# A change to a kernel

A Trainium2 kernel in Tile for eight cores. Each change is traced through the code before it is run; then its result is given, and at the end why.

## The inputs

From the reference program:

~~~python
kernel_name = 'mk_vit_tower_postln_d1_tok_img512_r4_294afb'
~~~

The reference program's inputs, by name, type and shape, before any split over the cores:

~~~text
x: bfloat16 [64, 3, 224, 224]
L0_tok_conv_w: bfloat16 [128, 3, 16, 16]
L0_tok_conv_b: bfloat16 [128]
L0_tok_cls_token: bfloat16 [1, 1, 128]
L0_tok_pos_emb: bfloat16 [1, 197, 128]
L0_tok_ln_f: bfloat16 [128]
L0_tok_ln1_0: bfloat16 [128]
L0_tok_qkv_0: bfloat16 [384, 128]
L0_tok_wo_0: bfloat16 [128, 128]
L0_tok_ln2_0: bfloat16 [128]
L0_tok_gate_0: bfloat16 [344, 128]
L0_tok_up_0: bfloat16 [344, 128]
L0_tok_down_0: bfloat16 [128, 344]
L0_tok_ln1_1: bfloat16 [128]
L0_tok_qkv_1: bfloat16 [384, 128]
L0_tok_wo_1: bfloat16 [128, 128]
L0_tok_ln2_1: bfloat16 [128]
L0_tok_gate_1: bfloat16 [344, 128]
L0_tok_up_1: bfloat16 [344, 128]
L0_tok_down_1: bfloat16 [128, 344]
L0_attn_Wq: bfloat16 [8, 16]
L0_attn_Wk: bfloat16 [8, 16]
L0_attn_Wv: bfloat16 [8, 16, 16]
L0_attn_Wm: bfloat16 [128, 128]
L0_ffn_ln_g: bfloat16 [128]
L0_ffn_ln_b: bfloat16 [128]
L0_ffn_w_r: bfloat16 [8, 128]
L0_ffn_b_r: bfloat16 [8]
L0_ffn_W1: bfloat16 [8, 128, 512]
L0_ffn_b1: bfloat16 [8, 512]
L0_ffn_W2: bfloat16 [8, 512, 128]
L0_ffn_b2: bfloat16 [8, 128]
~~~

## The kernel

This version passes the check below.

~~~python
import ml_dtypes
import numpy as np
import concourse.bass as bass
from concourse import mybir
F32 = mybir.dt.float32
BF = mybir.dt.bfloat16
ALU = mybir.AluOpType
ACTF = mybir.ActivationFunctionType
AX = mybir.AxisListType
NPAIR = 4
T = 198
TP = 2 * T
TH = T // 2
FT = [(0, 128), (128, 128), (256, 88)]
def input_shard_spec():
    return {"x": (("core_a", "core_b", "hbm"), None, None, None)}
def _bf(a):
    return np.asarray(a, np.float32).astype(ml_dtypes.bfloat16)
def _consts():
    p = np.arange(128)
    h, r = p // 16, p % 16
    bd = (h[:, None] == h[None, :]).astype(np.float32)
    rq = 0.5 * np.isin(r, [0, 1, 2, 7, 8, 9, 3, 4]).astype(np.float32)
    rk = 0.5 * np.isin(r, [0, 1, 2, 7, 8, 9, 5, 6]).astype(np.float32)
    m = np.arange(128)
    pad = [((p[:, None] == 64 * g + 16 * (m // 32)[None] + (m % 32)[None]) & ((m % 32) < 16)[None]).astype(np.float32) for g in range(2)]
    sel = (p[:, None] == 32 * np.arange(4)[None] + 16).astype(np.float32)
    cb = np.concatenate([np.eye(128), np.ones((128, 128)), bd, bd * rq[None], bd * rk[None], *pad, sel], 1)
    cf = np.zeros((128, 16), np.float32)
    cf[:, 0] = (p >= 58) & (p < 127)
    cf[:, 1] = np.isin(r, [0, 1, 2, 7, 8, 9])
    cf[:, 2] = np.where(np.isin(r, [3, 4, 5, 6]), -1.0, 0)
    cf[:, 3] = np.where(np.isin(r, [2, 9, 4]), -1.0, 0)
    cf[:, 4] = np.where(np.isin(r, [1, 8, 6]), -1.0, 0)
    cf[:, 5] = np.isin(r, [5, 6])
    for i in range(2):
        cf[:, 6 + 2 * i] = h % 2 == i
        cf[:, 7 + 2 * i] = np.isin(r, [3, 4]) & (h % 2 == i)
    cf = np.concatenate([cf, np.eye(128), np.full((128, 4), -0.5), 2 * np.eye(128)], 1).astype(np.float32)
    return _bf(cb), cf
class K:
    def __init__(self, tc, ins, outs):
        self.tc, self.nc, self.outs = tc, tc.nc, [o[:] for o in outs]
        self.ins = {k: v[:] for k, v in ins.items()}
    def setup(self):
        nc, ins = self.nc, self.ins
        W = self.W
        cb, cf = _consts()
        self.cb = W.tile([128, 900], BF, name="cb")
        self.cf = W.tile([128, 276], F32, name="cf")
        nc.sync.dma_start(out=self.cb[:], in_=nc.inline_tensor(cb, "kc_cb")[:])
        self.ident = self.cb[:, 0:128]
        self.ones = self.cb[:, 128:256]
        self.bd = self.cb[:, 256:384]
        self.pad = [self.cb[:, 640:768], self.cb[:, 768:896]]
        self.sel = self.cb[:, 896:900]
        self.identf = self.cf[:, 16:144]
        self.nhalf = self.cf[:, 144:148]
        self.ident2 = self.cf[:, 148:276]
        cw2 = self.sb([128, 16, 2, 64], BF, "hid", 3)
        nc.vector.memset(cw2[:].rearrange("p a b c -> p (a b c)"), 0.0)
        vec = W.tile([48, 128], BF, name="vecraw")
        nc.gpsimd.memset(vec[:], 0.0)
        self.xt = {}
        cw = self.sb([128, 768], BF, "cwraw", 1)
        nc.scalar.dma_start(out=cw[:], in_=ins["L0_tok_conv_w"].rearrange("d c p q -> d (c p q)"))
        self.load_x(0)
        nc.sync.dma_start(out=self.cf[:], in_=nc.inline_tensor(cf, "kc_cf")[:])
        for i, n in enumerate(["L0_tok_conv_b", "L0_tok_cls_token", "L0_tok_ln1_0", "L0_tok_ln2_0"]):
            src = ins[n][0] if n == "L0_tok_cls_token" else ins[n].rearrange("(o d) -> o d", o=1)
            nc.scalar.dma_start(out=vec[i : i + 1, :], in_=src)
        pe = self.sb([128, 2, 128], BF, "peraw", 1)
        nc.scalar.dma_start(out=pe[:, 0], in_=ins["L0_tok_pos_emb"][0, 0:128])
        nc.scalar.dma_start(out=pe[0:69, 1], in_=ins["L0_tok_pos_emb"][0, 128:197])
        self.raw0 = self.load_layer(0, nc.scalar)
        self.load_x(1)
        for j in range(2):
            nc.vector.tensor_copy(cw2[:, :, j, 0:48], cw[:].rearrange("d (k q) -> d q k", q=16))
        self.cw = W.tile([128, 16, 128], BF, name="cwT")
        for g in range(2):
            ps = self.pm([128, 1024], BF)
            for i in range(8):
                nc.tensor.transpose(ps[:, 128 * i : 128 * i + 128], cw2[:, 8 * g + i].rearrange("d a b -> d (a b)"), self.ident)
            dst = self.cw[:, 8 * g : 8 * g + 8].rearrange("p a b -> p (a b)")
            nc.vector.tensor_copy(dst, ps[:])
        self.vec = W.tile([128, 48], F32, name="vec")
        self.load_vec(vec[0:16], slice(0, 4))
        ps = self.pm([128, 1024], BF)
        nc.tensor.transpose(ps[:, 0:128], pe[:, 0], self.ident)
        nc.tensor.transpose(ps[:, 128:197], pe[0:69, 1], self.ident[0:69, 0:69])
        self.pos = W.tile([128, T], F32, name="pos")
        nc.vector.tensor_scalar(self.pos[:, 1:197], ps[:, 1:197], self.vec[:, 0:1], None, ALU.add)
        nc.vector.tensor_scalar(self.pos[:, 0:1], ps[:, 0:1], self.vec[:, 1:2], None, ALU.add)
        nc.vector.tensor_copy(self.pos[:, 197:198], self.pos[:, 0:1])
        self.va = []
        for i in range(6):
            t = W.tile([128, 2, 8, 32], BF, name=f"va{i}")
            nc.vector.memset(t[:, 0, :, 16:32], 1.0)
            nc.vector.tensor_copy(t[:, 1, :, 16:32], self.cf[:, 0:1].unsqueeze(2).to_broadcast([128, 8, 16]))
            self.va.append(t)
        self.nva = 0
        self.rc = W.tile([128, 24, 16], BF, name="rcall")
        self.nrc = 0
        self.cm = None
        self.m4 = W.tile([128, 2], F32, name="m4")
        nc.vector.memset(self.m4[:], 1.0)
        nc.vector.tensor_copy(self.m4[:, 1:2], self.cf[:, 0:1])
    def load_vec(self, raw, rows):
        ps = self.pm([128, 1024], BF)
        n = raw.shape[0]
        self.nc.tensor.transpose(ps[:, 0:n], raw, self.ident[0:n, 0:n])
        self.nc.vector.tensor_copy(self.vec[:, rows], ps[:, rows.start % 16 : rows.start % 16 + rows.stop - rows.start])
    def setup_late(self):
        nc, ins, W = self.nc, self.ins, self.W
        vec = W.tile([48, 128], BF, name="vecraw2")
        nc.gpsimd.memset(vec[:], 0.0)
        for i, n in enumerate(["L0_tok_ln1_1", "L0_tok_ln2_1", "L0_ffn_ln_g", "L0_ffn_ln_b", "L0_attn_Wq", "L0_attn_Wk"]):
            src = ins[n].rearrange("h d -> (h d)") if "attn" in n else ins[n]
            nc.sync.dma_start(out=vec[i : i + 1, :], in_=src.rearrange("(o d) -> o d", o=1))
        nc.sync.dma_start(out=vec[16:48, :], in_=ins["L0_ffn_b1"].rearrange("e (f d) -> (e f) d", d=128))
        raw1 = self.load_layer(1, nc.sync)
        wv = W.tile([128, 16], BF, name="wvraw")
        nc.sync.dma_start(out=wv[:], in_=ins["L0_attn_Wv"].rearrange("h d e -> (h d) e"))
        wm = W.tile([128, 128], BF, name="wmraw")
        nc.sync.dma_start(out=wm[:], in_=ins["L0_attn_Wm"])
        nc.sync.dma_start(out=vec[6:7, :], in_=ins["L0_tok_ln_f"].rearrange("(o d) -> o d", o=1))
        return vec, raw1, wv, wm
    def setup_late2(self, vec, raw1, wv, wm):
        nc, W = self.nc, self.W
        ps = self.pm([128, 1024], BF)
        nc.tensor.transpose(ps[:, 0:48], vec[:], self.ident[0:48, 0:48])
        nc.vector.tensor_copy(self.vec[:, 4:11], ps[:, 0:7])
        self.lnd = W.tile([128, 128], F32, name="lnd")
        nc.gpsimd.tensor_scalar(self.lnd[:], self.identf, self.vec[:, 10:11], 1.0, ALU.mult, ALU.mult)
        nc.vector.tensor_copy(self.vec[:, 16:48], ps[:, 16:48])
        yield
        yield from self.layer_weights_gen(1, raw1)
        yield
        self.awv = W.tile([128, 128], BF, name="awv")
        nc.gpsimd.tensor_tensor(
            self.awv[:].rearrange("p (h e) -> p h e", e=16),
            self.bd.rearrange("p (h e) -> p h e", e=16),
            wv[:].unsqueeze(1).to_broadcast([128, 8, 16]),
            ALU.mult,
        )
        aqk = W.tile([128, 2, 128], BF, name="aqk")
        self.awq, self.awk = aqk[:, 0], aqk[:, 1]
        nc.gpsimd.tensor_scalar(self.awq, self.cb[:, 384:512], self.vec[:, 8:9], None, ALU.mult)
        nc.gpsimd.tensor_scalar(self.awk, self.cb[:, 512:640], self.vec[:, 9:10], None, ALU.mult)
        self.awm = W.tile([128, 2, 128], BF, name="awm")
        self.pad_heads(self.awm, wm[:])
    def setup_experts(self):
        nc, ins, W = self.nc, self.ins, self.W
        self.w1 = W.tile([128, 8, 512], BF, name="w1")
        nc.sync.dma_start(out=self.w1[:], in_=ins["L0_ffn_W1"].rearrange("e d f -> d e f"))
        self.w2 = W.tile([128, 8, 4, 128], BF, name="w2")
        nc.sync.dma_start(out=self.w2[:], in_=ins["L0_ffn_W2"].rearrange("e (t f) d -> f e t d", f=128))
        wr = W.tile([8, 128], BF, name="wrraw")
        nc.sync.dma_start(out=wr[:], in_=ins["L0_ffn_w_r"])
        ps = self.pm([128, 1024], BF)
        nc.tensor.transpose(ps[:, 0:8], wr[:], self.ident[0:8, 0:8])
        self.wr = W.tile([128, 8], BF, name="wr")
        nc.vector.tensor_copy(self.wr[:], ps[:, 0:8])
        self.br = W.tile([128, 8], BF, name="br")
        nc.sync.dma_start(out=self.br[:], in_=ins["L0_ffn_b_r"].partition_broadcast(128))
        self.b2 = W.tile([8, 128], BF, name="b2")
        nc.sync.dma_start(out=self.b2[:], in_=ins["L0_ffn_b2"])
    def load_x(self, pr):
        nc, ins = self.nc, self.ins
        t = self.sb([128, 14, 224], BF, "hid", 3)
        self.xt[pr] = t
        for j in range(2):
            for c in range(3):
                eng = (nc.sync, nc.scalar, nc.gpsimd)[(c + j) % 3] if pr == 0 else nc.sync
                eng.dma_start(
                    out=t[64 * j + 16 * c : 64 * j + 16 * c + 16],
                    in_=ins["x"][2 * pr + j, c].rearrange("(h p) w -> p h w", p=16),
                )
    def load_x_at(self, i):
        t = self.sb([128, 14, 224], BF, "hid", 3)
        self.xt[0] = t
        for j in range(2):
            for c in range(3):
                self.nc.sync.dma_start(
                    out=t[64 * j + 16 * c : 64 * j + 16 * c + 16],
                    in_=self.ins["x"][bass.ds(2 * i + j, 1), c].rearrange("o (h p) w -> p (o h) w", p=16),
                )
    def load_layer(self, l, eng):
        ins = self.ins
        q = self.sb([128, 3, 128], BF, "qkvraw", 1)
        eng.dma_start(out=q[:], in_=ins[f"L0_tok_qkv_{l}"].rearrange("(a p) d -> p a d", p=128))
        wo = self.sb([128, 128], BF, "woraw", 1)
        eng.dma_start(out=wo[:], in_=ins[f"L0_tok_wo_{l}"])
        gu = self.sb([128, 2, 3, 128], BF, "guraw", 1)
        for i, n in enumerate(["gate", "up"]):
            w = ins[f"L0_tok_{n}_{l}"]
            eng.dma_start(out=gu[:, i, 0:2], in_=w[0:256].rearrange("(a p) d -> p a d", p=128))
            eng.dma_start(out=gu[0:88, i, 2], in_=w[256:344])
        dn = self.sb([128, 344], BF, "dnraw", 1)
        eng.dma_start(out=dn[:], in_=ins[f"L0_tok_down_{l}"])
        return q, wo, gu, dn
    def layer_weights_gen(self, l, raw):
        nc, W = self.nc, self.W
        q, wo, gu, dn = raw
        ln1 = self.vec[:, 2 + 2 * l : 3 + 2 * l]
        ln2 = self.vec[:, 3 + 2 * l : 4 + 2 * l]
        r = {}
        r["q"] = W.tile([128, 128], BF, name=f"wq{l}")
        r["v"] = W.tile([128, 128], BF, name=f"wv{l}")
        r["ke"] = W.tile([128, 128], BF, name=f"wke{l}")
        r["ko"] = W.tile([128, 128], BF, name=f"wko{l}")
        r["o"] = W.tile([128, 2, 128], BF, name=f"wo{l}")
        wot = self.sb([128, 128], BF, "wot", 1)
        r["d"] = W.tile([128, 3, 128], BF, name=f"wd{l}")
        r["gu"] = W.tile([128, 2, 344], BF, name=f"wgu{l}")
        self.wl.append(r)
        def scaled(out, in_, sc):
            if l == 0:
                nc.scalar.activation(out, in_, ACTF.Copy, scale=sc)
            else:
                nc.vector.tensor_scalar(out, in_, sc, None, ALU.mult)
        for n in ("ke", "ko"):
            nc.vector.memset(r[n][:], 0.0)
        ps = self.pm([128, 1024], BF)
        for i in range(3):
            nc.tensor.transpose(ps[:, 128 * i : 128 * i + 128], q[:, i], self.ident)
        nc.vector.tensor_scalar(r["q"][:], ps[:, 0:128], ln1, None, ALU.mult)
        nc.vector.tensor_scalar(r["v"][:], ps[:, 256:384], ln1, None, ALU.mult)
        for n, o in (("ke", 0), ("ko", 1)):
            nc.vector.tensor_scalar(
                r[n][:].rearrange("p (h d) -> p h d", d=16)[:, o::2, :],
                ps[:, 128:256].rearrange("p (h d) -> p h d", d=16)[:, o::2, :],
                ln1, None, ALU.mult,
            )
        yield
        ps = self.pm([128, 1024], BF)
        nc.tensor.transpose(ps[:, 384:512], wo[:], self.ident)
        for i in range(3):
            w = FT[i][1]
            nc.tensor.transpose(ps[0:w, 512 + 128 * i : 640 + 128 * i], dn[:, FT[i][0] : FT[i][0] + w], self.ident)
        nc.vector.tensor_copy(wot[:], ps[:, 384:512])
        for i in range(3):
            w = FT[i][1]
            scaled(r["d"][0:w, i], ps[0:w, 512 + 128 * i : 640 + 128 * i], 0.5)
        yield
        self.pad_heads(r["o"], wot[:])
        ps = self.pm([128, 1024], BF)
        for i in range(2):
            for a in range(3):
                w = FT[a][1]
                nc.tensor.transpose(ps[:, 384 * i + 128 * a : 384 * i + 128 * a + w], gu[0:w, i, a], self.ident[0:w, 0:w])
        for i in range(2):
            scaled(r["gu"][:, i], ps[:, 384 * i : 384 * i + 344], ln2)
    def pad_heads(self, dst, w):
        ps = self.pm([128, 512], F32)
        for g in range(2):
            self.nc.tensor.matmul(ps[:, 128 * g : 128 * g + 128], lhsT=self.pad[g], rhs=w, start=True, stop=True)
        self.nc.vector.tensor_copy(dst[:].rearrange("p a b -> p (a b)"), ps[:, 0:256])
    def pm(self, shape, dt):
        return self.P.tile(shape, dt, tag="m", name="pm")
    def sb(self, shape, dt, tag, bufs=2):
        return self.S.tile(shape, dt, tag=tag, name=tag, bufs=bufs)
    @staticmethod
    def tok(i):
        o = (i // 2) * T + (i % 2) * 70
        return slice(o, o + 128)
    @staticmethod
    def tok2(i):
        o = (i // 2) * T + (i % 2) * TH
        return slice(o, o + TH)
    def embed(self, pr):
        nc = self.nc
        xs = [self.sb([128, T], F32, f"x{2 * pr + j}", 1) for j in range(2)]
        xt = self.xt[pr][:].rearrange("p h (w q) -> p h w q", q=16)
        ps = [self.pm([128, 512], F32) for _ in range(2)]
        for q in range(16):
            for j in range(2):
                sl = slice(64 * j, 64 * j + 48)
                nc.tensor.matmul(ps[j][:, 0:196], lhsT=self.cw[sl, q], rhs=xt[sl, :, :, q], start=(q == 0), stop=(q == 15))
        yield 9
        for j in range(2):
            nc.vector.tensor_tensor(xs[j][:, 1:197], ps[j][:, 0:196], self.pos[:, 1:197], ALU.add)
            nc.vector.tensor_copy(xs[j][:, 0:198:197], self.pos[:, 0:198:197])
            self.xs[2 * pr + j] = xs[j]
            self.sq[2 * pr + j] = self.square(xs[j], nc.vector)
    def square(self, x, eng=None):
        sq = self.sb([128, T], BF, "sq", 6)
        (eng or self.nc.gpsimd).tensor_tensor(sq[:], x[:], x[:], ALU.mult)
        return sq
    def shared(self):
        if self.cm is None:
            self.cm = self.pm([128, 512], F32)
        return self.cm
    def rms_cols(self, sq, split=False, o=456, dt=F32):
        nc = self.nc
        cm = self.shared()
        ms = cm[:, o : o + 2]
        n = TH if split else 128
        for i in range(2):
            lhsT = sq[:, i:T:2] if split else sq[:, self.tok(i)]
            nc.tensor.matmul(ms[0:n, i : i + 1], lhsT=lhsT, rhs=self.ones[:, 0:1], start=True, stop=True)
        yield 1.3
        ve = self.sb([128, 2], F32, "ve", 8)
        nc.vector.tensor_scalar(ve[0:n], ms[0:n], 1.0 / 128, 1e-6, ALU.mult, ALU.add)
        r = self.sb([128, 2], dt, "rr" if dt == F32 else "rb", 8)
        with nc.allow_low_precision(reason="the scale feeds a bf16 product"):
            nc.gpsimd.tensor_tensor(r[0:n], ve[0:n], self.nhalf[0:n, 0:2], ALU.pow)
        return r
    def norm_a(self, sq, o=456):
        return self.rms_cols(sq, o=o, dt=BF)
    def norm_b(self, x, r):
        nc = self.nc
        bc = self.shared()[:, 256:454]
        for i, (t0, t1) in enumerate(((0, 128), (128, 198))):
            nc.tensor.matmul(
                bc[:, t0:t1], lhsT=r[:, i : i + 1].to_broadcast([128, 128]), rhs=self.ident[:, 128 - (t1 - t0) : 128], start=True, stop=True
            )
        yield 1.5
        h = self.sb([128, T], BF, "h", 6)
        nc.vector.tensor_tensor(h[:], x[:], bc, ALU.mult)
        return h
    def vmm(self, hT, wv, ps):
        for i in range(2):
            self.nc.tensor.matmul(ps[:, 256 + 128 * i : 384 + 128 * i], lhsT=hT[:, self.tok(i)], rhs=wv, start=True, stop=True)
    def vaug(self, ps):
        va = self.va[self.nva % 6]
        self.nva += 1
        self.nc.vector.tensor_tensor(
            va[:, :, :, 0:16],
            ps[:, 256:512].rearrange("p (a h d) -> p a h d", a=2, d=16),
            self.m4[:].unsqueeze(2).unsqueeze(3).to_broadcast([128, 2, 8, 16]),
            ALU.mult,
        )
        return va
    def scores(self, k, q, scale):
        nc = self.nc
        st = [self.P.tile([128, 2, 512], F32, tag="s", name="s", bufs=2) for _ in range(2)]
        for j in range(2):
            for g in range(4):
                sl = slice(32 * g, 32 * g + 32)
                nc.tensor.matmul(st[g // 2][:, g % 2, T * j : T * j + T], lhsT=k[sl, self.tok(j)], rhs=q[sl, 0:T], start=True, stop=True)
        ps = []
        for s in st:
            p = self.sb([128, 2, TP], BF, "p", 8)
            nc.scalar.activation(p[:], s[:, :, 0:TP], ACTF.Exp, scale=scale)
            ps.append(p)
        return ps
    def scores_max(self, k, q, scale):
        nc = self.nc
        ps = [self.sb([128, 2, TP], BF, "p", 8) for _ in range(2)]
        for g in range(4):
            sl = slice(32 * g, 32 * g + 32)
            for i in range(2):
                s = self.P.tile([128, 2, 512], F32, tag="s", name="s", bufs=2)[:, 0, 0:T]
                nc.tensor.matmul(s, lhsT=q[sl, self.tok(i)], rhs=k[sl, 0:T], start=True, stop=True)
                mx = self.sb([128, 2], F32, "ve", 8)
                nc.vector.tensor_reduce(mx[:, 0:1], s, AX.X, ALU.max)
                nc.vector.tensor_scalar(mx[:, 1:2], mx[:, 0:1], -scale, None, ALU.mult)
                e = self.sb([128, T], BF, "h", 6)
                nc.scalar.activation(e[:], s, ACTF.Exp, scale=scale, bias=mx[:, 1:2])
                tp = self.pm([128, 1024], BF)
                for j in range(2):
                    nc.tensor.transpose(tp[:, 128 * j : 128 * j + 128], e[:, self.tok(j)], self.ident)
                for j in range(2):
                    if i == 0:
                        dst, src = slice(T * j, T * j + 128), slice(128 * j, 128 * j + 128)
                    else:
                        dst, src = slice(T * j + 128, T * j + T), slice(128 * j + 58, 128 * j + 128)
                    nc.vector.tensor_copy(ps[g // 2][:, g % 2, dst], tp[:, src])
        return ps
    def pv(self, pt, va, on_act):
        nc = self.nc
        o = self.P.tile([128, 512], F32, tag="o", name="o", bufs=1)
        for g in range(2):
            for j in range(2):
                for c in range(4):
                    h = 4 * g + c
                    nc.tensor.matmul(
                        o[32 * c : 32 * c + 32, T * g : T * g + T],
                        lhsT=va[:, j, h, :],
                        rhs=pt[h % 2][h // 4][:, h // 2 % 2, T * j : T * j + T],
                        start=(j == 0), stop=(j == 1),
                    )
        raw = self.sb([128, TP], BF, "raw", 3)
        if on_act:
            nc.scalar.copy(raw[:], o[:, 0:TP])
        else:
            nc.vector.tensor_copy(raw[:], o[:, 0:TP])
        yield 5
        for i in range(2):
            for g in range(2):
                nc.tensor.matmul(
                    o[:, 400 + 8 * i + 4 * g : 404 + 8 * i + 4 * g],
                    lhsT=raw[:, T * g + 70 * i : T * g + 70 * i + 128], rhs=self.sel, start=True, stop=True,
                )
        rc = self.rc[:, self.nrc]
        self.nrc += 1
        with nc.allow_low_precision(reason="softmax scale feeds a bf16 matmul"):
            nc.vector.reciprocal(rc, o[:, 400:416])
        return o, raw, rc
    def pv_scale(self, o, raw, rc):
        nc = self.nc
        for g in range(2):
            for i, (t0, t1) in enumerate(((0, 128), (128, 198))):
                for c in range(4):
                    nc.tensor.matmul(
                        o[32 * c : 32 * c + 32, T * g + t0 : T * g + t1],
                        lhsT=rc[:, 8 * i + 4 * g + c : 8 * i + 4 * g + c + 1].to_broadcast([128, 32]),
                        rhs=self.ident[:, 128 - (t1 - t0) : 128],
                        start=True, stop=True,
                    )
        oT = self.sb([128, 2, T], BF, "oT", 4)
        nc.vector.tensor_tensor(oT[:].rearrange("p a t -> p (a t)"), raw[:], o[:, 0:TP], ALU.mult)
        return oT
    def qke(self, h, w):
        nc = self.nc
        ps = self.pm([128, 512], F32)
        nc.tensor.matmul(ps[:, 0:T], lhsT=w["q"][:], rhs=h[:], start=True, stop=True)
        nc.tensor.matmul(ps[:, T:TP], lhsT=w["ke"][:], rhs=h[:], start=True, stop=True)
        qk = self.sb([128, TP], BF, "q", 6)
        nc.scalar.copy(qk[:], ps[:, 0:TP])
        return qk
    def kov(self, h, w):
        nc = self.nc
        ps = self.pm([128, 512], F32)
        nc.tensor.matmul(ps[:, 0:T], lhsT=w["ko"][:], rhs=h[:], start=True, stop=True)
        self.vmm(h, w["v"][:], ps)
        ko = self.sb([128, T], BF, "ko", 6)
        nc.scalar.copy(ko[:], ps[:, 0:T])
        return ko, self.vaug(ps)
    def wo(self, x, w, oT):
        nc = self.nc
        ps = self.shared()
        for g in range(2):
            nc.tensor.matmul(ps[:, 0:T], lhsT=w["o"][:, g], rhs=oT[:, g], start=(g == 0), stop=(g == 1))
        yield 1.4
        nc.vector.tensor_tensor(x[:], x[:], ps[:, 0:T], ALU.add)
        return self.square(x)
    def glu1(self, w, h):
        nc = self.nc
        a = self.sb([128, 3, T], BF, "a", 4)
        pg = self.pm([128, 512], F32)
        for i in range(2):
            nc.tensor.matmul(pg[:, T * i : T * i + T], lhsT=w["gu"][:, 0, FT[i][0] : FT[i][0] + 128], rhs=h[:], start=True, stop=True)
        th = self.sb([128, TP], BF, "th", 3)
        nc.scalar.activation(th[:], pg[:, 0:TP], ACTF.Tanh, scale=0.5)
        t1 = self.sb([128, TP], BF, "t1", 3)
        nc.vector.scalar_tensor_tensor(t1[:], th[:], 1.0, pg[:, 0:TP], ALU.add, ALU.mult)
        yield 5
        pu = self.pm([128, 512], F32)
        for i in range(2):
            nc.tensor.matmul(pu[:, T * i : T * i + T], lhsT=w["gu"][:, 1, FT[i][0] : FT[i][0] + 128], rhs=h[:], start=True, stop=True)
        nc.vector.tensor_tensor(a[:, 0:2].rearrange("p a t -> p (a t)"), t1[:], pu[:, 0:TP], ALU.mult)
        return a
    def glu2(self, w, h, a):
        nc = self.nc
        pg = self.pm([128, 512], F32)
        for i in range(2):
            nc.tensor.matmul(pg[0:88, T * i : T * i + T], lhsT=w["gu"][:, i, 256:344], rhs=h[:], start=True, stop=True)
        th = self.sb([128, TP], BF, "th", 3)
        nc.scalar.activation(th[0:88, 0:T], pg[0:88, 0:T], ACTF.Tanh, scale=0.5)
        t1 = self.sb([128, TP], BF, "t1", 3)
        nc.vector.scalar_tensor_tensor(t1[0:88, 0:T], th[0:88, 0:T], 1.0, pg[0:88, 0:T], ALU.add, ALU.mult)
        nc.vector.tensor_tensor(a[0:88, 2], t1[0:88, 0:T], pg[0:88, T:TP], ALU.mult)
    def down(self, x, w, a):
        nc = self.nc
        ps = self.shared()
        for i, (f0, fw) in enumerate(FT):
            nc.tensor.matmul(ps[:, 0:T], lhsT=w["d"][0:fw, i], rhs=a[0:fw, i], start=(i == 0), stop=(i == 2))
        yield 1.4
        nc.vector.tensor_tensor(x[:], x[:], ps[:, 0:T], ALU.add)
        return self.square(x)
    def ln_stats(self, x4, n):
        nc = self.nc
        mv = self.sb([128, 4, 2], F32, "mv", 6)
        st = self.sb([128, 4, 6], F32, "st", 4)
        for i in range(n):
            nc.vector.bn_stats(st[0:TH, i], x4[:, i])
        for i in range(n):
            nc.vector.bn_aggr(mv[0:TH, i], st[0:TH, i])
        ve = self.sb([128, 4], F32, "ve", 8)
        nc.vector.tensor_scalar(ve[0:TH, 0:n].unsqueeze(2), mv[0:TH, 0:n, 1:2], 1e-5, None, ALU.add)
        r = self.sb([128, 4], F32, "lr", 8)
        nc.gpsimd.tensor_tensor(r[0:TH, 0:n], ve[0:TH, 0:n], self.nhalf[0:TH, 0:n], ALU.pow)
        return mv[0:TH], r[0:TH]
    def neg_mean(self, mv, r, n):
        nm = self.sb([128, 4], F32, "nm", 6)[0:TH]
        self.nc.vector.scalar_tensor_tensor(nm[:, 0:n].unsqueeze(2), mv[:, 0:n, 0:1], -1.0, r[:, 0:n].unsqueeze(2), ALU.mult, ALU.mult)
        return nm
    def trans2(self, x2):
        tp = self.pm([128, 1024], BF)[:, 0:200].rearrange("p (a t) -> p a t", a=2)
        for i in range(2):
            self.nc.tensor.transpose(tp[:, i, 0:TH], x2[:, i], self.ident[0:TH, 0:TH])
        return tp[:, :, 0:TH]
    def pre2a(self, sq):
        return (yield from self.rms_cols(sq, True))
    def pre2b(self, x, r):
        nc = self.nc
        ps = self.pm([128, 512], F32)
        for i in range(2):
            nc.tensor.matmul(ps[0:TH, 128 * i : 128 * i + 128], lhsT=x[:, i:T:2], rhs=self.lnd[:], start=True, stop=True)
        h0 = self.sb([128, 2, 128], F32, "h0", 9)[0:TH]
        for i in range(2):
            nc.scalar.activation(h0[:, i], ps[0:TH, 128 * i : 128 * i + 128], ACTF.Copy, scale=r[0:TH, i : i + 1])
        yield 6
        return h0, *self.ln_stats(h0, 2)
    def pre2c(self, h0, mv, rs):
        nc = self.nc
        nm = self.neg_mean(mv, rs, 2)
        xn = self.sb([128, 2, 128], BF, "xn", 4)[0:TH]
        for i in range(2):
            nc.gpsimd.tensor_scalar(xn[:, i], h0[:, i], rs[:, i : i + 1], nm[:, i : i + 1], ALU.mult, ALU.add)
        return xn
    def pre2d(self, xn):
        tp = self.trans2(xn)
        xT = self.sb([128, T], BF, "h", 6)
        self.nc.scalar.copy(xT[:].rearrange("p (a t) -> p a t", a=2), tp)
        return xT
    def pre2e(self, xT):
        nc = self.nc
        cf = self.cf
        ps = self.pm([128, 512], F32)
        nc.tensor.matmul(ps[:, 0:T], lhsT=self.awq, rhs=xT[:], start=True, stop=True)
        nc.tensor.matmul(ps[:, T:TP], lhsT=self.awk, rhs=xT[:], start=True, stop=True)
        w = self.sb([128, TP], F32, "qw", 2)
        nc.scalar.activation(w[:], ps[:, 0:TP], ACTF.Identity, scale=cf[:, 2:3], bias=cf[:, 1:2])
        v = self.sb([128, TP], F32, "qv", 2)
        nc.vector.tensor_tensor(v[:], w[:], ps[:, 0:TP], ALU.mult)
        hi = self.sb([128, TP], BF, "qhi", 2)
        nc.vector.tensor_copy(hi[:], v[:])
        yield 6
        pv = self.pm([128, 512], F32)
        self.vmm(xT, self.awv[:], pv)
        return hi, v, self.vaug(pv)
    def pre2f(self, hi, v, va):
        nc = self.nc
        cf = self.cf
        qk = self.sb([128, TP], BF, "q", 6)
        qf = self.sb([128, T], BF, "qf", 2)
        kf = self.sb([128, T], BF, "kf", 2)
        ko = self.sb([128, T], BF, "ko", 6)
        nc.vector.scalar_tensor_tensor(kf[:], hi[:, T:TP], cf[:, 4:5], v[:, T:TP], ALU.mult, ALU.add)
        nc.vector.scalar_tensor_tensor(qf[:], hi[:, 0:T], cf[:, 3:4], v[:, 0:T], ALU.mult, ALU.add)
        nc.vector.tensor_scalar(qk[:, 0:T], qf[:], cf[:, 5:6], None, ALU.add)
        nc.scalar.activation(qk[:, T:TP], kf[:], ACTF.Identity, scale=cf[:, 6:7], bias=cf[:, 7:8])
        nc.gpsimd.tensor_scalar(ko[:], kf[:], cf[:, 8:9], cf[:, 9:10], ALU.mult, ALU.add)
        return qk, ko, va
    def post2a(self, im, h0, oT):
        nc = self.nc
        pr, j = divmod(im, 2)
        if j == 0:
            self.h1[pr] = self.sb([128, 4, 128], F32, f"h1_{pr}", 1)[0:TH]
            self.hh[pr] = self.sb([128, TP], BF, f"hh{pr}", 1)
        ps = self.shared()
        for i in range(2):
            for g in range(2):
                nc.tensor.matmul(ps[0:TH, 128 * i : 128 * i + 128], lhsT=oT[:, g, self.tok2(i)], rhs=self.awm[:, g], start=(g == 0), stop=(g == 1))
        yield 1.4
        u = self.sb([128, 2, 128], F32, "u", 4)[0:TH]
        nc.vector.scalar_tensor_tensor(
            u.rearrange("p a b -> p (a b)"), h0.rearrange("p a b -> p (a b)"), 2.0, ps[0:TH, 0:256], ALU.mult, ALU.add
        )
        return u, *self.ln_stats(u, 2)
    def post2b(self, im, u, mv, r1):
        nc = self.nc
        pr, j = divmod(im, 2)
        h1 = self.h1[pr]
        nm = self.neg_mean(mv, r1, 2)
        for i in range(2):
            nc.gpsimd.tensor_scalar(h1[:, 2 * j + i], u[:, i], r1[:, i : i + 1], nm[:, i : i + 1], ALU.mult, ALU.add)
        t = self.sb([128, 2], F32, "t4", 4)[0:TH]
        nc.vector.tensor_tensor(t, r1[:, 0:2], r1[:, 0:2], ALU.mult)
        nc.vector.tensor_tensor(t.unsqueeze(2), t.unsqueeze(2), mv[:, 0:2, 1:2], ALU.mult)
        nc.vector.tensor_scalar(t, t, 1e-5, None, ALU.add)
        r2 = self.sb([128, 4], F32, "lr", 8)[0:TH]
        nc.gpsimd.tensor_tensor(r2[:, 0:2], t, self.nhalf[0:TH, 0:2], ALU.pow)
        return r2
    def post2c(self, im, r2):
        nc = self.nc
        pr, j = divmod(im, 2)
        hn = self.sb([128, 2, 128], BF, "xn", 4)[0:TH]
        for i in range(2):
            nc.scalar.activation(hn[:, i], self.h1[pr][:, 2 * j + i], ACTF.Copy, scale=r2[:, i : i + 1])
        return hn
    def post2d(self, im, hn):
        pr, j = divmod(im, 2)
        tp = self.trans2(hn)
        hh = self.hh[pr][:, T * j : T * j + T].rearrange("p (a t) -> p a t", a=2)
        self.nc.vector.tensor_scalar(hh, tp, self.vec[:, 6:7], self.vec[:, 7:8], ALU.mult, ALU.add)
    def gates(self, pr, h1, hh):
        nc = self.nc
        ps = self.pm([128, 512], F32)[0:TH]
        for i in range(4):
            nc.tensor.matmul(ps[:, 8 * i : 8 * i + 8], lhsT=hh[:, self.tok2(i)], rhs=self.wr[:], start=True, stop=True)
        lg = self.sb([128, 4, 8], F32, "lg")[0:TH]
        nc.vector.tensor_tensor(
            lg, ps[:, 0:32].rearrange("p (a e) -> p a e", e=8), self.br[0:TH].unsqueeze(1).to_broadcast([TH, 4, 8]), ALU.add
        )
        mx = self.sb([128, 4, 8], F32, "mx")[0:TH]
        for i in range(4):
            nc.vector.max(mx[:, i], lg[:, i])
        sm = self.sb([128, 4], F32, "sm")[0:TH]
        nc.vector.tensor_tensor(sm.unsqueeze(2), mx[:, :, 0:1], mx[:, :, 1:2], ALU.add)
        df = self.sb([128, 4, 8], F32, "df")[0:TH]
        nc.vector.scalar_tensor_tensor(df, lg, 2.0, sm.unsqueeze(2).to_broadcast([TH, 4, 8]), ALU.mult, ALU.subtract)
        yield
        th = self.sb([128, 4, 8], F32, "gth")[0:TH]
        nc.scalar.activation(th, df, ACTF.Tanh, scale=0.5)
        mk = self.sb([128, 4, 8], F32, "mk")[0:TH]
        nc.vector.tensor_tensor(mk, lg, mx[:, :, 1:2].to_broadcast([TH, 4, 8]), ALU.is_ge)
        nc.vector.tensor_scalar(th, th, 0.5, 0.5, ALU.mult, ALU.add)
        gt = self.sb([128, 4, 32], BF, "gt", 2)[0:TH]
        nc.vector.memset(gt, 0.0)
        nc.vector.tensor_tensor(gt[:, :, 0:8], th, mk, ALU.mult)
        yield
        tp = self.pm([128, 1024], BF)
        nc.tensor.transpose(tp[:, 0:TH], gt.rearrange("p a b -> p (a b)"), self.ident[0:TH, 0:TH])
        gT = self.sb([128, 128], BF, "gT")
        nc.vector.tensor_copy(gT[:, 0:TH], tp[:, 0:TH])
        self.gd[pr] = self.D.tile([8, TP], BF, name=f"gd{pr}")
        for i in range(4):
            nc.sync.dma_start(out=self.gd[pr][:, self.tok2(i)], in_=gT[32 * i : 32 * i + 8, 0:TH])
    def experts(self, prs, tags):
        tc, nc = self.tc, self.nc
        nb = len(prs)
        gf = self.sb([8, 2, TP], BF, "gf", 2)
        gbc = []
        for b, pr in enumerate(prs):
            t = self.sb([128, 8, TP], BF, "hid", 3)
            nc.sync.dma_start(out=t[:], in_=self.gd[pr].partition_broadcast(128))
            nc.sync.dma_start(out=gf[:, b], in_=self.gd[pr][:])
            gbc.append(t)
        yield False
        acc, hq, pend = [], [], []
        def mult():
            hd, e, f = hq.pop(0)
            hg = self.sb([128, 2, TP], BF, "hg", 5)
            if nb == 1:
                nc.vector.tensor_tensor(hg[:], hd[:], gbc[0][:, e].unsqueeze(1).to_broadcast([128, 2, TP]), ALU.mult)
            else:
                for b in range(2):
                    nc.vector.tensor_tensor(hg[:, b], hd[:, b], gbc[b][:, e], ALU.mult)
            pend.append((hg, e, f))
        def w2():
            hg, e, f = pend.pop(0)
            if not acc:
                acc.extend(self.P.tile([128, 512], F32, tag=t, name=t, bufs=1 if t == "o" else None) for t in tags)
                if nb == 1:
                    for i in range(4):
                        nc.tensor.matmul(
                            acc[0][0:TH, 128 * i : 128 * i + 128], lhsT=gf[:, 0, self.tok2(i)], rhs=self.b2[:], start=(i == 0), stop=False
                        )
            elif nb == 1 and f == 0 and e >= 4:
                i = e - 4
                nc.tensor.matmul(
                    acc[0][0:TH, 128 * i : 128 * i + 128], lhsT=self.ident2[0:TH, 0:TH], rhs=self.h1[prs[0]][:, i], start=False, stop=False
                )
            for b in range(2):
                if nb == 1:
                    for i in range(4):
                        nc.tensor.matmul(
                            acc[0][0:TH, 128 * i : 128 * i + 128], lhsT=hg[:, b, self.tok2(i)], rhs=self.w2[:, e, f + b],
                            start=False, stop=(e == 7 and f + b == 3 and i == 3),
                        )
                else:
                    nc.tensor.matmul(acc[b][:, 0:TP], lhsT=self.w2[:, e, f], rhs=hg[:, b], start=(e == 0 and f == 0), stop=False)
        for e in range(8):
            for f in range(0, 4, 3 - nb):
                s = self.P.tile([128, 2, 512], F32, tag="s", name="s", bufs=2)
                hd = self.sb([128, 2, TP], BF, "p", 8)
                for b in range(2):
                    fb = f + b if nb == 1 else f
                    nc.tensor.matmul(
                        s[:, b, 0:TP], lhsT=self.w1[:, e, 128 * fb : 128 * fb + 128], rhs=self.hh[prs[b % nb]][:], start=True, stop=True
                    )
                if nb == 1:
                    for b in range(2):
                        nc.scalar.activation(hd[:, b], s[:, b, 0:TP], ACTF.Gelu, bias=self.vec[:, 16 + 4 * e + f + b : 17 + 4 * e + f + b])
                else:
                    nc.scalar.activation(hd[:], s[:, :, 0:TP], ACTF.Gelu, bias=self.vec[:, 16 + 4 * e + f : 17 + 4 * e + f])
                hq.append((hd, e, f))
                if not self.hold:
                    for _ in range(min(2, len(hq))):
                        mult()
                    for _ in range(min(2, max(len(pend) - 2, 0))):
                        w2()
                yield e == 7 and f + 3 - nb >= 4
        while hq:
            mult()
        while pend:
            w2()
            yield True
        us = []
        if nb == 1:
            with tc.manual_schedule(engines={mybir.EngineType.DVE, mybir.EngineType.PE}):
                for j in range(2):
                    u = acc[0][0:TH, 256 * j : 256 * j + 256].rearrange("p (a b) -> p a b", a=2)
                    us.append((prs[0], j, u, *self.ln_stats(u, 2)))
                for pr, j, u, mv, r in us:
                    y = self.y[pr][0:TH, 2 * j : 2 * j + 2] if pr < NPAIR - 1 else self.ylast[j][0:TH]
                    if j == 1:
                        nm = self.neg_mean(mv, r, 2)
                    for i in range(2):
                        if j == 0:
                            nc.vector.tensor_scalar(y[:, i], u[:, i], mv[:, i, 0:1], r[:, i : i + 1], ALU.subtract, ALU.mult)
                        else:
                            nc.scalar.activation(y[:, i], u[:, i], ACTF.Identity, scale=r[:, i : i + 1], bias=nm[:, i : i + 1])
                    self.done(pr, j)
            return
        else:
            for b in range(nb):
                nc.tensor.matmul(acc[b][:, 0:TP], lhsT=self.b2[:], rhs=gf[:, b], start=False, stop=True)
            at = []
            for b in range(nb):
                t = self.sb([128, TP], F32, "qw", 2)
                (nc.vector.tensor_copy if b == 0 else nc.scalar.copy)(t[:], acc[b][:, 0:TP])
                at.append(t)
            yield True
            for b in range(nb):
                ps = self.pm([128, 512], F32)
                for i in range(4):
                    nc.tensor.transpose(ps[0:TH, 128 * i : 128 * i + 128], at[b][:, self.tok2(i)], self.identf)
                u = self.sb([128, 4, 128], F32, "uf", 2)[0:TH]
                h1 = self.h1[prs[b]]
                nc.vector.scalar_tensor_tensor(
                    u.rearrange("p a b -> p (a b)"), h1.rearrange("p a b -> p (a b)"), 2.0, ps[0:TH, 0:512], ALU.mult, ALU.add
                )
                us.append((prs[b], u, *self.ln_stats(u, 4)))
                yield True
        for pr, u, mv, r in us:
            nm = self.neg_mean(mv, r, 4)
            y = self.y[pr][0:TH]
            for i in range(4):
                if i % 2 == 0:
                    nc.vector.tensor_scalar(y[:, i], u[:, i], mv[:, i, 0:1], r[:, i : i + 1], ALU.subtract, ALU.mult)
                else:
                    nc.scalar.activation(y[:, i], u[:, i], ACTF.Identity, scale=r[:, i : i + 1], bias=nm[:, i : i + 1])
            self.done(pr, 1)
            yield True
    def softmax_flag(self):
        nc = self.nc
        rc = self.rc[:].rearrange("p a b -> p (a b)")
        ok = self.sb([128, 384], BF, "ok", 1)
        nc.vector.tensor_scalar(ok[:], rc, 1e30, None, ALU.is_le)
        nc.vector.scalar_tensor_tensor(ok[:], rc, 1e-30, ok[:], ALU.is_ge, ALU.mult)
        mn = self.sb([128, 1], BF, "okm", 1)
        nc.vector.tensor_reduce(mn[:], ok[:], AX.X, ALU.min)
        ps = self.pm([128, 512], F32)
        nc.tensor.matmul(ps[0:16, 0:64], lhsT=mn[:].to_broadcast([128, 16]), rhs=self.ones[:, 0:64], start=True, stop=True)
        nc.vector.tensor_copy(self.fl[0:16], ps[0:16, 0:64])
    def send(self, cc, n):
        nc = self.nc
        p, j, every = self.sends[n]
        w = every.shape[2]
        y = self.y[p] if j is None else self.ylast[j]
        inc = cc.remote_dma_broadcast_einops(
            every[0:TH], y[0:TH].rearrange("p a b -> p (a b)"), remote_sem=cc.sems[n], repeat="R p f -> S p R f"
        )
        cc.wait_inc(cc.sems[n], inc, acquire=[every[0:TH]])
        ev = every[:].rearrange("p r (i d) -> p r i d", d=256)
        ov = self.outs[0].rearrange("(r q) t d -> q r (t d)", r=8)
        for i in range(w // 256):
            o = ov[2 * p + (j or 0) + i]
            for r0 in (0, 4):
                (nc.scalar if r0 and j is not None else nc.sync).dma_start(
                    out=o[r0 : r0 + 4, 0 : (T - 2) * 128].rearrange("r (t d) -> t r d", d=256),
                    in_=ev[0 : TH - 1, r0 : r0 + 4, i],
                )
            nc.sync.dma_start(
                out=o[:, (T - 2) * 128 : (T - 1) * 128].rearrange("r (t d) -> t r d", t=1), in_=ev[TH - 1 : TH, :, i, 0:128]
            )
    def run(self):
        tc, nc = self.tc, self.nc
        everyone = [list(range(8))]
        with (
            tc.sbuf_pool(name="W", bufs=1) as self.W,
            tc.sbuf_pool(name="S", bufs=2) as self.S,
            tc.tile_pool(name="P", bufs=3, space=_space("PSUM")) as self.P,
            tc.tile_pool(name="D", bufs=1, space=_space("DRAM")) as self.D,
        ):
            self.setup()
            self.y = [self.W.tile([128, 4, 128], BF, name=f"y{i}") for i in range(NPAIR - 1)]
            self.ylast = [self.W.tile([128, 2, 128], BF, name=f"ylast{j}") for j in range(2)]
            self.sends = [(i, None, self.W.tile([128, 8, 512], BF, name=f"every{i}")) for i in range(NPAIR - 1)]
            self.sends += [(NPAIR - 1, j, self.W.tile([128, 8, 256], BF, name=f"last{j}")) for j in range(2)]
            every = [e[2][:] for e in self.sends]
            self.fl = self.W.tile([16, 64], BF, name="fl")
            flags = self.W.tile([16, 8, 64], BF, name="flags")
            ex = self.pipeline()
            with tc.collective(replica_groups=everyone, shared_outs=[flags[:], *every], sems=NPAIR + 2) as cc:
                def done(p, j):
                    if p == NPAIR - 1:
                        self.send(cc, p + j)
                    elif j != 0:
                        self.send(cc, p)
                self.done = done
                with tc.manual_schedule(engines={mybir.EngineType.PE}):
                    self.softmax_flag()
                    inc = cc.remote_dma_broadcast_einops(flags[:], self.fl[:], remote_sem=cc.sems[NPAIR + 1], repeat="R p f -> S p R f")
                    cc.wait_inc(cc.sems[NPAIR + 1], inc, acquire=[flags[:]])
                    groups = [lambda: ex, lambda: self.experts((2,), ["m"]), lambda: self.experts((3,), ["o"])]
                    live = []
                    while live or groups:
                        if groups and (not live or live[-1][1]):
                            g = groups.pop(0)()
                            live.append([g, next(g)])
                            continue
                        for g in live[::-1]:
                            try:
                                g[1] = next(g[0])
                            except StopIteration:
                                live.remove(g)
            total = self.W.tile([1, 1], F32, name="total")
            nc.vector.tensor_reduce(total[:], flags[0:1, :, 0], AX.X, ALU.add)
            count = self.W.tile([1, 1], mybir.dt.int32, name="count")
            nc.vector.tensor_copy(count[:], total[:])
            rv = nc.values_load(count[:], min_val=0, max_val=1024)
            with tc.If(rv < 1024):
                self.fallback(every, everyone)
    def fallback(self, every, everyone):
        tc, nc = self.tc, self.nc
        yb = self.D.tile([NPAIR, TH, 512], BF, name="yb")
        with tc.For_i(0, NPAIR, 1) as i:
            self.load_x_at(i)
            self.drain(self.embed(0))
            self.nrc = 0
            for im in range(2):
                x = self.xs[im]
                for l in range(2):
                    w = self.wl[l]
                    self.cm = None
                    h = self.drain(self.norm_b(x, self.drain(self.norm_a(self.sq[im]))))
                    qk = self.qke(h, w)
                    ko, va = self.kov(h, w)
                    oT = self.attend(qk, ko, va, 0.25)
                    self.cm = None
                    self.sq[im] = self.drain(self.wo(x, w, oT))
                    self.cm = None
                    h = self.drain(self.norm_b(x, self.drain(self.norm_a(self.sq[im]))))
                    a = self.drain(self.glu1(w, h))
                    self.glu2(w, h, a)
                    self.cm = None
                    self.sq[im] = self.drain(self.down(x, w, a))
                self.cm = None
                u = self.drain(self.pre2b(x, self.drain(self.pre2a(self.sq[im]))))
                qk, ko, va = self.pre2f(*self.drain(self.pre2e(self.pre2d(self.pre2c(*u)))))
                oT = self.attend(qk, ko, va, 1.0)
                self.cm = None
                v = self.drain(self.post2a(im, u[0], oT))
                self.post2d(im, self.post2c(im, self.post2b(im, *v)))
            self.drain(self.gates(0, self.h1[0], self.hh[0]))
            self.done = lambda p, j: None
            self.drain(self.experts((0,), ["m"]))
            nc.sync.dma_start(out=yb[bass.ds(i, 1)].rearrange("o p f -> p (o f)"), in_=self.y[0][0:TH].rearrange("p a b -> p (a b)"))
        for p in range(NPAIR - 1):
            nc.sync.dma_start(out=self.y[p][0:TH].rearrange("p a b -> p (a b)"), in_=yb[p])
        for j in range(2):
            nc.sync.dma_start(out=self.ylast[j][0:TH].rearrange("p a b -> p (a b)"), in_=yb[NPAIR - 1, :, 256 * j : 256 * j + 256])
        with tc.collective(replica_groups=everyone, shared_outs=every, sems=NPAIR + 1) as cc:
            for n in range(NPAIR + 1):
                self.send(cc, n)
    def attend(self, qk, ko, va, scale):
        q = qk[:, 0:T]
        p = self.scores_max(qk[:, T:TP], q, scale), self.scores_max(ko[:], q, scale)
        return self.pv_scale(*self.drain(self.pv(p, va, True)))
    @staticmethod
    def drain(g):
        while True:
            try:
                next(g)
            except StopIteration as e:
                return e.value
    def pipeline(self):
        tc = self.tc
        self.wl = []
        self.xs, self.sq, self.h1, self.hh, self.gd = {}, {}, {}, {}, {}
        st = {}
        NI = 8
        def gen(f):
            def g(*args):
                r = f(*args)
                if hasattr(r, "__next__"):
                    yield from r
            return g
        sched = {}
        def at(h, pos, f, *args):
            sched.setdefault(h, []).append((pos, f, args))
        def emb(p):
            yield from self.embed(p)
            if p + 2 < NPAIR:
                self.load_x(p + 2)
        def late(k):
            if k == -1:
                if "w0" not in st:
                    st["w0"] = self.layer_weights_gen(0, self.raw0)
                next(st["w0"], None)
            elif k == 0:
                st["late"] = self.setup_late2(*self.setup_late())
            elif k == 1:
                next(st["late"], None)
            else:
                self.setup_experts()
        def exp(n):
            if "ex" not in st:
                st["ex"] = self.experts((0, 1), ["o", "m"])
                next(st["ex"])
            for _ in range(n):
                next(st["ex"])
                yield 6
        def norm_a(i, o=456):
            st["dg", i] = yield from self.norm_a(self.sq[i], o)
        def norm_b(i):
            st["h", i] = yield from self.norm_b(self.xs[i], st["dg", i])
        def qke(l, i):
            st["qk", l, i] = self.qke(st["h", i], self.wl[l])
        def kov(l, i):
            st["ko", l, i], st["va", l, i] = self.kov(st["h", i], self.wl[l])
        def s0(l, i):
            qk = st["qk", l, i]
            st["p0", i] = self.scores(qk[:, T:TP], qk[:, 0:T], 0.25 if l < 2 else 1.0)
        def s1(l, i):
            st["p1", i] = self.scores(st["ko", l, i][:], st["qk", l, i][:, 0:T], 0.25 if l < 2 else 1.0)
        def pv(l, i):
            st["o", i] = yield from self.pv((st["p0", i], st["p1", i]), st["va", l, i], True)
        def rb(i):
            st["oT", i] = self.pv_scale(*st["o", i])
        def wo(l, i):
            self.sq[i] = yield from self.wo(self.xs[i], self.wl[l], st["oT", i])
        def g1(l, i):
            st["a", i] = yield from self.glu1(self.wl[l], st["h", i])
        def g2(l, i):
            self.glu2(self.wl[l], st["h", i], st["a", i])
        def down(l, i):
            self.sq[i] = yield from self.down(self.xs[i], self.wl[l], st["a", i])
        def pre2a(i):
            st["r", i] = yield from self.pre2a(self.sq[i])
        def pre2b(i):
            st["u", i] = yield from self.pre2b(self.xs[i], st["r", i])
            st["h0", i] = st["u", i][0]
        def pre2c(i):
            st["xn", i] = self.pre2c(*st["u", i])
        def pre2d(i):
            st["xT", i] = self.pre2d(st["xn", i])
        def pre2e(i):
            st["hv", i] = yield from self.pre2e(st["xT", i])
        def pre2f(i):
            st["qk", 2, i], st["ko", 2, i], st["va", 2, i] = self.pre2f(*st["hv", i])
        def post2a(i):
            st["u", i] = yield from self.post2a(i, st["h0", i], st["oT", i])
        def post2b(i):
            st["r2", i] = self.post2b(i, *st["u", i])
        def post2c(i):
            st["hn", i] = self.post2c(i, st["r2", i])
        def post2d(i):
            self.post2d(i, st["hn", i])
        def gates(p, k):
            if k == 0:
                st["g", p] = self.gates(p, self.h1[p], self.hh[p])
            next(st["g", p], None)
        for i in range(NI):
            for l in range(3):
                h = 2 * (NI * l + i) + 2 * (l == 2)
                if l == 0:
                    if i % 2 == 0:
                        at(h - 4, 0.5, emb, i // 2)
                    if i < 2:
                        at(-4, 9.1 + i, norm_a, i, 456 + 2 * i)
                    else:
                        at(h - 4, 9.1, norm_a, i)
                    at(h - 3, 5, norm_b, i)
                    at(h - 2, 4, qke, 0, i)
                    at(h - 1, 4, kov, 0, i)
                at(h - 1, 4.5, s0, l, i)
                at(h, 4.5, s1, l, i)
                at(h + 2, 2, pv, l, i)
                at(h + 3, 2, rb, i)
                if l < 2:
                    at(h + 4, 1, wo, l, i)
                    at(h + 5, 1.2, norm_a, i)
                    at(h + 6, 1.1, norm_b, i)
                    at(h + 7, 3, g1, l, i)
                    at(h + 8, 3, g2, l, i)
                    at(h + 9, 2.2, down, l, i)
                if l == 0:
                    at(h + 10, 1.2, norm_a, i)
                    at(h + 11, 1.1, norm_b, i)
                    at(h + 12, 4, qke, 1, i)
                    at(h + 13, 4, kov, 1, i)
                elif l == 1:
                    at(h + 10, 1.2, pre2a, i)
                    at(h + 11, 3, pre2b, i)
                    at(h + 12, 3, pre2c, i)
                    at(h + 13, 3, pre2d, i)
                    at(h + 14, 4, pre2e, i)
                    at(h + 15, 1.6, pre2f, i)
                else:
                    at(h + 4, 1, post2a, i)
                    at(h + 5, 3, post2b, i)
                    at(h + 6, 3, post2c, i)
                    at(h + 7, 3, post2d, i)
                    if i % 2 == 1:
                        for k in range(3):
                            at(h + 8 + k, 5, gates, i // 2, k)
        at(-4, 0.6, late, -1)
        at(-1, 9, late, -1)
        at(1, 9, late, -1)
        at(2, 9, late, 0)
        for k in (6, 8, 14, 17, 24):
            at(k, 9, late, 1)
        at(14, 9, late, 2)
        for k in range(50, max(sched) + 1):
            at(k, 6, exp, 2 if k < 52 else 3)
        with tc.manual_schedule(engines={mybir.EngineType.PE}):
            for k in sorted(sched):
                n = 0
                self.cm = None
                self.hold = k < 53
                q = []
                for pos, f, a in sched[k]:
                    q.append((pos, n, gen(f)(*a)))
                    n += 1
                while q:
                    q.sort(key=lambda e: e[:2])
                    _, _, g = q.pop(0)
                    try:
                        pos = next(g)
                        q.append((pos, n, g))
                        n += 1
                    except StopIteration:
                        pass
        return st["ex"]
def _space(n):
    return getattr(bass.MemoryType, n)
def kernel(tc, ins, outs):
    K(tc, ins, outs).run()
~~~

## The check

Each version is built for the chip and then run in the instruction-level simulator with its race detector on. The run must end, and the outputs must be finite and agree with the reference within bounds. A version can fail by a data race, a semaphore race, a deadlock, NaN or inf, wrong values, a read of memory that it has not written, or a refusal by the build. The simulator fills memory that was never written with NaN and refuses most reads of bytes that still belong to an earlier tile. Tile gives a tile its slot at its first write; tiles of one tag take their slots in the order in which the code first writes them, while other ready work may be reordered; a deadlock over slots is found when the kernel is built.

## Change 1, to the kernel above

~~~diff
--- before.py
+++ after.py
@@ -277,7 +277,7 @@
             for j in range(2):
                 sl = slice(64 * j, 64 * j + 48)
                 nc.tensor.matmul(ps[j][:, 0:196], lhsT=self.cw[sl, q], rhs=xt[sl, :, :, q], start=(q == 0), stop=(q == 15))
-        yield 9
+        yield 0.55
         for j in range(2):
             nc.vector.tensor_tensor(xs[j][:, 1:197], ps[j][:, 0:196], self.pos[:, 1:197], ALU.add)
             nc.vector.tensor_copy(xs[j][:, 0:198:197], self.pos[:, 0:198:197])
@@ -1010,7 +1010,7 @@
         at(14, 9, late, 2)
         for k in range(50, max(sched) + 1):
             at(k, 6, exp, 2 if k < 52 else 3)
-        with tc.manual_schedule(engines={mybir.EngineType.PE}):
+        with tc.manual_schedule(engines={mybir.EngineType.PE, mybir.EngineType.DVE}):
             for k in sorted(sched):
                 n = 0
                 self.cm = None
~~~

### Trace

1. Hunk one: in `embed`, `yield 9` becomes `yield 0.55`. It moves the two DVE adds, the two edge copies, the DVE `square` and the following `load_x(p + 2)`. This touches tags `m` (PSUM, 3 one-bank slots), `x0`..`x7`, `sq` (6) and `hid` (3). Hunk two: the pipeline's `manual_schedule` also takes DVE, so all DVE work traced there runs in traced order. No shape, semaphore or address is written differently.

2. Does the new position reorder PE work? Embeds stand at `at(h - 4, 0.5, emb, i // 2)` for i = 0, 2, 4, 6, hours -4, 0, 4, 8. The nearest other entry is `late` at 0.6 in hour -4; in the other hours the nearest is `wo` at 1. Nothing falls between 0.5 and 0.55. The part behind the yield has no PE instruction, so PE order and the order of `m` tiles stay.

3. Are reads still behind writes? `norm_a` reads `self.sq[i]` at 9.1 or 10.1, after 0.55. `self.pos` comes from setup. The weights part traced at 0.6 does not feed the embed. Values are the same.

4. `hid`: setup makes cw2, xt0, xt1. `load_x(2)` in hour -4 takes cw2's slot, whose last readers are setup's transposes. `load_x(3)` in hour 0 takes xt0's, read by PE in hour -4. xt1's readers in hour 0 stand before that load. First-write order is the same. Closed.

5. Can in-order DVE close a cycle through `m`? With 9 it could: two embed tiles live, then a shared tile and a rotating one behind them. Now hour 4 runs: two embed tiles, both read by DVE at 0.55, then `wo` takes `cm`, and its add follows at 1.4. `glu1` reads pg before its `yield 5` and only then takes pu. `norm_b` at 5 resumes at once, since 1.5 is the lowest position. Hence at most `cm` plus one rotating tile, or two embed tiles. Hour -4: two embed tiles, released, then one weights tile, then `cm`. Closed.

6. Late hours: `acc` holds one `m` slot from the first `w2()`, at the earliest hour 53. The last `post2a` is in hour 52, so `cm` is gone; `post2d` (55) and `gates` (56 to 58) take one tile each and read it in the same step. Two of three slots.

7. `o`, one slot: `pv` at h+2, `pv_scale` at h+3, next `pv` at h+4. The last is h = 48: 50 and 51, and `acc` takes `o` from 53. `s`, two slots: each `scores` call fills two, and ACT reads both before later traced writes.

8. `p`, 8 slots: hour h-1 makes two, hour h two, h+1 two more (6); at h+2 position 2 the `pv` releases four before `s1` at 4.5. Expert hidden tiles: 2 + 2 + 3 = 7 while `hold`, an eighth in hour 53, then `mult()` twice releases two. Score tiles ended with `pv` at 50, position 2, before exp at 6. `hg`, 5 slots: pend 2, plus 2 makes 4, then `w2` takes two. Closed.

9. `sq`, whose order did change: at hour 8 the two embed squares, one pending from `down` in hour 7 and one from `wo` make 4 of 6. `h`: hour 11 holds A-tiles of i = 6, 7, a layer-one tile of i = 0 and a GLU tile of i = 2, 4 of 6. `h0`: written at 2i+27, last read at 2i+38, 6 of 9. `qv`, `qhi`: written 2i+30, read 2i+31, one live of 2. `a`: h+7 to h+9, 2 of 4.

10. Do single-slot weight tags block? Layer 0's parts are traced at -4, -1 and 1; `load_layer(1)` at hour 2 follows the last. `wot` is written at -1 and read at 1. Layer 1's q and ke come at hour 8, used at 12; its `o` at 17, used at 20. DVE never waits for a producer traced later.

11. The fallback drains `embed` at once, so the yield value does nothing. The tail keeps its own schedule. Same-engine DVE dependences still get waits, since tracing of tiles is unchanged.

12. Weighing: the riskiest change is DVE order against the three `m` slots. It closes with `yield 0.55`, which puts the embed's reads ahead of every other `m` tile in the hour; the traced order itself is then an execution that fits all the slots counted. A residual risk is a tag miscounted in the long pipeline, which would show as a deadlock. The forecast is a pass.

Verdict before the run: it passes the check (chance of passing: 87 in 100).

### Result

The version passed the check.

## Why change 1 passed

A near version deadlocked:

~~~text
concourse.bass_interp.DeadlockException: Deadlock detected!
Tile pm_640 (needed by I-641, InstMatmult from kernel.py::418) is waiting for a slot of tag 'm' of pool 'P' (bufs=3); all of that tag's slots are held by pm_581, pm_582, pm_615.
If the tiles on a line above must be live at the same time, raise bufs= for their tag or give some of them another tag.
Core 0, ins I-642, InstMatmult from kernel.py::419 deadlocked waiting for instruction I-641, InstMatmult from kernel.py::418 to start in instruction I-642
Core 0, ins I-644, InstTensorCopy from kernel.py::421 deadlocked waiting for instruction I-641, InstMatmult from kernel.py::418 to complete in instruction I-644
[cut]
~~~

From that version to this one:

~~~diff
--- before.py
+++ after.py
@@ -278,5 +278,5 @@
                 sl = slice(64 * j, 64 * j + 48)
                 nc.tensor.matmul(ps[j][:, 0:196], lhsT=self.cw[sl, q], rhs=xt[sl, :, :, q], start=(q == 0), stop=(q == 15))
-        yield 9
+        yield 0.55
         for j in range(2):
             nc.vector.tensor_tensor(xs[j][:, 1:197], ps[j][:, 0:196], self.pos[:, 1:197], ALU.add)
~~~

The riskiest place is hour 4 of the pipeline, with PE and DVE both held to traced order and only three `m` slots. The embed takes two slots and `wo` takes a third through `shared()`. That one stays live because `norm_a` for image 4 writes and reads it at 9.1. At position 4 `qke` needs a fourth.

With `yield 0.55` the adds that read the embed tiles precede all of this on DVE, so two slots are free again.

The near version differs only in `yield 9`. Counting ids from pm_581 and pm_582: 32 embed matmuls, then pm_615 for `wo`, the `pv` instructions, and pm_640 for `qke`, whose matmuls are I-641 and I-642 with copy I-644. This matches the message. There the adds stand on DVE behind `nc.vector.reciprocal(rc, o[:, 400:416])` at position 5. That reciprocal needs the `self.sel` matmuls, which PE reaches only after I-641, and I-641 waits for the adds to free a slot. The DVE half of the cycle is derived from the code; the printed part of the message shows only the slots and the `qke` instructions that wait for I-641.

In the original kernel `yield 9` also stands, but DVE was outside `manual_schedule`, so the ready adds could run before the reciprocal. The deciding rule comes from the code and the message: slots return only after the holder's traced accesses.

On a chip. No chip run of this version is shown, and a pass in the simulator leaves that open.

The trace in hindsight. The forecast was right. Step 5 decided it: it named hour 4, two embed tiles, `cm` and a rotating tile, though not the reciprocal that closes the near version's cycle. Step 2's "in the other hours the nearest is `wo` at 1" is false for hour 0, where it is `qke` at 4. Step 6's gates "(56 to 58) take one tile each" is false: hour 57 takes none. Step 9's "one pending from `down` in hour 7" is false: `down` first runs in hour 9, so hour 8 has 3 of 6 `sq` tiles. Step 10's "DVE never waits for a producer traced later" was asserted, not enumerated. The pass settles the residual doubt about a miscounted tag.

To carry over. When a second engine is put under traced order, check for each tag whether the instruction that frees a slot is traced behind one that needs work the other engine issues only after getting that slot.
